# A change to a kernel

A Trainium2 kernel in raw Bass. Each change is traced through the code before it is run; then its result is given, and at the end why.

## The inputs

From the reference program:

~~~python
kernel_name = 'mk_rec_standalone_d1_rec_r8_170cd6'
~~~

The reference program's inputs, by name, type and shape:

~~~text
r_numerical: float32 [512, 13]
r_cat_features: int32 [512, 26]
L0_rec_emb_tables: float32 [26, 12500, 128]
L0_rec_bw0: float32 [16, 512]
L0_rec_bb0: float32 [512]
L0_rec_bw1: float32 [512, 256]
L0_rec_bb1: float32 [256]
L0_rec_bw2: float32 [256, 128]
L0_rec_bb2: float32 [128]
L0_rec_tw0: float32 [480, 1024]
L0_rec_tb0: float32 [1024]
L0_rec_tw1: float32 [1024, 1024]
L0_rec_tb1: float32 [1024]
L0_rec_tw2: float32 [1024, 512]
L0_rec_tb2: float32 [512]
L0_rec_tw3: float32 [512, 256]
L0_rec_tb3: float32 [256]
L0_rec_tw4: float32 [256, 1]
L0_rec_tb4: float32 [1]
~~~

## The kernel

This version passes the check below.

~~~python
from contextlib import ExitStack
import concourse.bass as bass
import numpy as np
from concourse import mybir
F32 = mybir.dt.float32
F32R = mybir.dt.float32r
I32 = mybir.dt.int32
U32 = mybir.dt.uint32
ALU = mybir.AluOpType
ACT = mybir.ActivationFunctionType
P = 128
B = 512
E = 128
T = 26
V = 12500
NF = T + 1
NUM_DENSE, PAD_DENSE = 13, 16
TILE = 128
TILES = B // TILE
HALF = 256
HALVES = B // HALF
TOP_PAD = 480
QUAD = 32
WIN = NF // 2
SLOTS = WIN + 1
KT = 4
BOTTOM = [(1, 4), (4, 2), (2, 1), (2, KT)]
TOP = [(KT, 8), (8, 8), (8, 4), (4, 2)]
LAYERS = BOTTOM + TOP + [(2, 1)]
TOP0, TOP1, TOP2, TOP3, LAST = range(len(BOTTOM), len(LAYERS))
BIAS_COLS = [sum(mt for _, mt in LAYERS[:n]) for n in range(len(LAYERS))]
BANK_TABLES = 4
BANKS = -(-T // BANK_TABLES)
GROUP = P // QUAD
DOT_ROWS = (GROUP - 1) * QUAD + NF
CHUNK = 8
CHUNKS = TILE // (GROUP * CHUNK)
W_RING = 4
W_AHEAD = W_RING - 1
ROW_RING = 36
PIECE = 1024
LOADS = [(0, m, 2) for m in range(0, 8, 2)] + [(1, m, 1) for m in range(8)] + [(2, m, 1) for m in range(4)] + [(3, 0, 2)]
def bank_tables(bank):
    return range(bank * BANK_TABLES, min(T, (bank + 1) * BANK_TABLES))
def order():
    groups, pieces, work = [], [], []
    def group(layer, m, at, n, split):
        piece = None
        if split:
            piece = len(pieces)
            pieces.append(dict(layer=layer, m=m, group=len(groups)))
        groups.append(dict(layer=layer, m=m, at=at, n=n, piece=piece,
                           split_result=layer == TOP1 or (split and layer < TOP3)))
        return ("group", len(groups) - 1)
    def layer(n, at, cols, split=False):
        return [group(n, m, at, cols, split) for m in range(LAYERS[n][1])]
    def banks(b):
        return [("bank", b * BANKS + j) for j in range(BANKS)]
    def chunks(b):
        return [("chunk", b * CHUNKS + c) for c in range(CHUNKS)]
    def between(main, side, places):
        out = []
        for at, x in enumerate(main):
            out += [y for y, p in zip(side, places) if p == at] + [x]
        return out + [y for y, p in zip(side, places) if p >= len(main)]
    def solo(tile):
        return layer(TOP0, tile * TILE, TILE) + layer(TOP1, tile * TILE, TILE)
    main = [x for n in range(len(BOTTOM)) for x in layer(n, 0, B)]
    work += between(main, banks(0)[0:5], BETWEEN_BOTTOM)
    work += [("first", 0)] + banks(0)[5:] + chunks(0)
    work += between(solo(0), [("first", 1)] + banks(1) + chunks(1), BETWEEN_TILE0)
    work += between(solo(1), [("piece", n) for n in range(W_AHEAD)] + [("first", 2)] + banks(2) + chunks(2), BETWEEN_TILE1)
    main = layer(TOP2, 0, HALF, True) + layer(TOP3, 0, HALF, True) + layer(LAST, 0, HALF)
    side = [("pairs", 2), ("first", 3)] + banks(3) + chunks(3) + [("pairs", 3)]
    work += between(main, side, BETWEEN_HALF0)
    for n in (TOP0, TOP1, TOP2, TOP3):
        work += layer(n, HALF, HALF, True)
    work += layer(LAST, HALF, HALF)
    return groups, pieces, work
BETWEEN_BOTTOM = [5, 5, 7, 9, 11]
BETWEEN_TILE0 = [0] + [0, 0, 5, 9, 11, 12, 13] + [14, 15, 15, 15]
BETWEEN_TILE1 = [1, 4, 7] + [0] + [0, 0, 3, 6, 9, 10, 11] + [12, 13, 14, 15]
BETWEEN_HALF0 = [0, 0] + [0, 0, 1, 1, 2, 3, 4] + [5, 5, 5, 5] + [6]
def dlrm(nc, cat, dense, emb, bottom_w, top_w, last_w, biases, last_bias, identity, b_mask, out):
    groups, pieces, work = order()
    n_bottom = sum(mt for _, mt in BOTTOM)
    def split_results(i):
        return sum(g["split_result"] for g in groups[:i])
    def writer(g, k, i):
        source = 1 if g["layer"] == 3 else g["layer"] - 1
        return max(n for n in range(i) if groups[n]["layer"] == source and groups[n]["m"] == k)
    ctx = ExitStack()
    with ctx:
        def sb(name, shape, dt=F32):
            return ctx.enter_context(nc.sbuf_tensor(name, shape, dt))
        def sem(name):
            return ctx.enter_context(nc.semaphore(name))
        cat_i = sb("cat_i", [P, TILES * T], I32)
        wrap = sb("wrap", [P, TILES * T])
        row_f = sb("row_f", [P, TILES * T])
        table_base = sb("table_base", [P, TILES * T], I32)
        row_index = sb("row_index", [P, TILES * T], U32)
        rows = sb("rows", [P, ROW_RING, E])
        ident = sb("ident", [P, P])
        mask = sb("mask", [P, WIN, CHUNK], U32)
        bias = sb("bias", [P, BIAS_COLS[LAST]])
        bias_last = sb("bias_last", [1, 1])
        feats = sb("feats", [P, QUAD, GROUP, QUAD])
        bottom_full = sb("bottom_full", [P, B])
        x_dense = bottom_full[0:PAD_DENSE, :]
        pairs = sb("pairs", [P, KT, B])
        pairs_hi = sb("pairs_hi", [P, KT, HALF], F32R)
        pairs_lo = sb("pairs_lo", [P, KT, HALF], F32R)
        plain = sb("plain", [P, 8 * TILE])
        logits = plain[0:1, 0:B]
        split_of = {n: [sb(f"top{n - TOP0}_{part}", [P, LAYERS[n][1] * HALF], F32R) for part in ("hi", "lo")]
                    for n in (TOP0, TOP1, TOP2)}
        full = sb("full", [P, 2, HALF])
        last_x = sb("last_x", [P, 2, HALF])
        raw = [sb(f"raw{n}", [P, mt * kt * P]) for n, (kt, mt) in enumerate(TOP)]
        raw_last = sb("raw_last", [P, 2])
        w_hi = sb("w_hi", [P, W_RING, PIECE], F32R)
        w_lo = sb("w_lo", [P, W_RING, PIECE], F32R)
        bottom_at = [sum(kt * mt * P for kt, mt in BOTTOM[:n]) for n in range(len(BOTTOM) + 1)]
        raw_bottom = raw[2]
        turned = ctx.enter_context(nc.psum_tensor("turned", [P, 2, BANK_TABLES, TILE], F32))
        dots = ctx.enter_context(nc.psum_tensor("dots", [P, 2, CHUNK, P], F32))
        acc = ctx.enter_context(nc.psum_tensor("acc", [P, 2, B], F32))
        cat_loaded, dense_loaded, bias_loaded = sem("cat_loaded"), sem("dense_loaded"), sem("bias_loaded")
        ident_loaded, mask_loaded = sem("ident_loaded"), sem("mask_loaded")
        bottom_loaded = [sem(f"bottom{n}_loaded") for n in range(len(BOTTOM))]
        top_loaded = [sem(f"top{n}_{m}_loaded") for n, m, _ in LOADS]
        last_loaded, bias_last_loaded = sem("last_loaded"), sem("bias_last_loaded")
        gathered = [sem(f"gathered{u}") for u in range(TILES * BANKS)]
        stored = sem("stored")
        base_ready = sem("base_ready")
        index_step = sem("index_step")
        zeroed = sem("zeroed")
        w_hi_ready, w_lo_ready = sem("w_hi_ready"), sem("w_lo_ready")
        group_done = sem("group_done")
        taken = sem("taken")
        lo_ready = sem("lo_ready")
        bank_turned = sem("bank_turned")
        even_moved, odd_moved = sem("even_moved"), sem("odd_moved")
        first_moved = sem("first_moved")
        chunk_done = sem("chunk_done")
        a_moved = sem("a_moved")
        b_moved = sem("b_moved")
        pairs_hi_ready, pairs_lo_ready = sem("pairs_hi_ready"), sem("pairs_lo_ready")
        def result(i):
            g = groups[i]
            layer, m, at, n = g["layer"], g["m"], g["at"], g["n"]
            if g["split_result"]:
                return full[:, split_results(i) % 2, 0:n]
            if layer == 2:
                return bottom_full[:, :]
            if layer in (0, 3):
                return pairs[:, m, :]
            if layer in (1, TOP0):
                return plain[:, m * n:(m + 1) * n]
            assert layer == TOP3
            return last_x[:, m, :]
        def split_result(g):
            hi, lo = split_of[g["layer"]]
            c = g["m"] * HALF + g["at"] % HALF
            return hi[:, c:c + g["n"]], lo[:, c:c + g["n"]]
        def plain_x(g, k):
            layer, at, n = g["layer"], g["at"], g["n"]
            if layer == 0:
                return x_dense
            if layer in (1, TOP0):
                return pairs[:, k, at:at + n]
            if layer == LAST:
                return last_x[:, k, :]
            return plain[:, k * n:(k + 1) * n]
        def split_x(g, k):
            if g["layer"] == TOP0:
                return pairs_hi[:, k, :], pairs_lo[:, k, :]
            hi, lo = split_of[g["layer"] - 1]
            return hi[:, k * HALF:(k + 1) * HALF], lo[:, k * HALF:(k + 1) * HALF]
        def weights(layer, m):
            kt = LAYERS[layer][0]
            if layer < len(BOTTOM):
                at = bottom_at[layer] + m * kt * P
                return raw_bottom[0:PAD_DENSE if layer == 0 else P, at:at + kt * P]
            if layer == LAST:
                return raw_last[:, :]
            return raw[layer - TOP0][:, m * kt * P:(m + 1) * kt * P]
        def weights_loaded(eng, layer, m):
            if layer < len(BOTTOM):
                eng.wait_ge(bottom_loaded[layer], 16)
            elif layer == LAST:
                eng.wait_ge(last_loaded, 16)
            else:
                load = next(x for x, (n, first, count) in enumerate(LOADS)
                            if n == layer - TOP0 and first <= m < first + count)
                eng.wait_ge(top_loaded[load], 16)
        block = ctx.enter_context(nc.Block())
        @block.sync
        def _(sp):
            sp.dma_start(cat_i[:, :], cat).then_inc(cat_loaded, 16)
            sp.wait_ge(zeroed, 1)
            sp.dma_start(x_dense[0:NUM_DENSE, :], dense).then_inc(dense_loaded, 16)
            for n in range(len(BOTTOM)):
                parts = PAD_DENSE if n == 0 else P
                c = slice(bottom_at[n], bottom_at[n + 1])
                sp.dma_start(raw_bottom[0:parts, c], bottom_w[0:parts, c]).then_inc(bottom_loaded[n], 16)
                if n == 0:
                    sp.dma_start(bias[:, :], biases).then_inc(bias_loaded, 16)
            sp.dma_start(ident[:, :], identity).then_inc(ident_loaded, 16)
            sp.dma_start(mask[:, :, :], b_mask).then_inc(mask_loaded, 16)
            for x, (n, m, count) in enumerate(LOADS):
                if x >= 2:
                    sp.wait_ge(gathered[x - 2], 16 * len(bank_tables((x - 2) % BANKS)))
                if (n, m) == (2, 0):
                    sp.wait_ge(group_done, n_bottom)
                size = TOP[n][0] * P
                c = slice(m * size, (m + count) * size)
                sp.dma_start(raw[n][:, c], top_w[n][:, c]).then_inc(top_loaded[x], 16)
            sp.dma_start(raw_last[:, :], last_w).then_inc(last_loaded, 16)
            sp.dma_start(bias_last[:, :], last_bias).then_inc(bias_last_loaded, 16)
            sp.wait_ge(taken, len(groups))
            sp.dma_start(out, logits).then_inc(stored, 16)
            sp.wait_ge(stored, 16)
        @block.gpsimd
        def _(pool):
            nc.gpsimd.iota(table_base[:, :].rearrange("p (b t) -> p b t", b=TILES),
                           pattern=[[0, TILES], [V, T]], base=0, channel_multiplier=0).then_inc(base_ready, 1)
            pool.wait_ge(index_step, 3)
            for b in range(TILES):
                for j in range(BANKS):
                    last = b * T + max(bank_tables(j)) - ROW_RING
                    if last >= 0:
                        pool.wait_ge(bank_turned, last // T * BANKS + last % T // BANK_TABLES + 1)
                    for t in bank_tables(j):
                        c = b * T + t
                        pool.indirect_dma_start(
                            rows[:, c % ROW_RING, :], None, emb,
                            bass.IndirectOffsetOnAxis(ap=row_index[:, c:c + 1], axis=0),
                        ).then_inc(gathered[b * BANKS + j], 16)
        @block.tensor
        def _(pe):
            def plain_group(i):
                g = groups[i]
                kt = LAYERS[g["layer"]][0]
                w = weights(g["layer"], g["m"])
                cols = P if g["layer"] < LAST else 1
                weights_loaded(pe, g["layer"], g["m"])
                if g["layer"] == 0:
                    pe.wait_ge(dense_loaded, 16)
                if i >= 2:
                    pe.wait_ge(taken, i - 1)
                if g["layer"] == TOP0:
                    pe.wait_ge(b_moved, (g["at"] // TILE + 1) * CHUNKS)
                for k in range(kt):
                    if g["m"] == 0 and g["layer"] not in (0, TOP0):
                        pe.wait_ge(taken, writer(g, k, i) + 1)
                    mm = pe.matmul(acc[0:cols, i % 2, 0:g["n"]], w[:, k * cols:(k + 1) * cols], plain_x(g, k),
                                   start=k == 0, stop=k == kt - 1)
                mm.then_inc(group_done, 1)
            def split_group(i):
                g = groups[i]
                kt = LAYERS[g["layer"]][0]
                slot = g["piece"] % W_RING
                pe.wait_ge(w_hi_ready, g["piece"] + 1)
                pe.wait_ge(w_lo_ready, g["piece"] + 1)
                pe.wait_ge(taken, i - 1)
                if g["layer"] == TOP0:
                    pe.wait_ge(pairs_hi_ready, 2)
                    pe.wait_ge(pairs_lo_ready, 2)
                for k in range(kt):
                    hi, lo = split_x(g, k)
                    wh = w_hi[:, slot, k * P:(k + 1) * P]
                    wl = w_lo[:, slot, k * P:(k + 1) * P]
                    if g["m"] == 0 and g["layer"] > TOP0:
                        pe.wait_ge(taken, writer(g, k, i) + 1)
                    pe.matmul(acc[:, i % 2, 0:HALF], wh, hi, start=k == 0, stop=False)
                    pe.matmul(acc[:, i % 2, 0:HALF], wl, hi, start=False, stop=False)
                    if g["m"] == 0 and g["layer"] > TOP0:
                        pe.wait_ge(lo_ready, split_results(writer(g, k, i) + 1))
                    mm = pe.matmul(acc[:, i % 2, 0:HALF], wh, lo, start=False, stop=k == kt - 1)
                mm.then_inc(group_done, 1)
            def bank(u):
                b, j = divmod(u, BANKS)
                pe.wait_ge(gathered[u], 16 * len(bank_tables(j)))
                if u == 0:
                    pe.wait_ge(ident_loaded, 16)
                if u >= 2:
                    pe.wait_ge(odd_moved if u % 2 else even_moved, u // 2)
                for t in bank_tables(j):
                    tr = pe.transpose(turned[:, u % 2, t % BANK_TABLES, :], rows[:, (b * T + t) % ROW_RING, :], ident[:, :])
                tr.then_inc(bank_turned, 1)
            def chunk(n):
                b, c = divmod(n, CHUNKS)
                if c == 0:
                    done = (b + 1) * BANKS
                    pe.wait_ge(even_moved, (done + 1) // 2)
                    pe.wait_ge(odd_moved, done // 2)
                    pe.wait_ge(first_moved, b + 1)
                if n >= 2:
                    pe.wait_ge(b_moved, n - 1)
                for x in range(CHUNK):
                    i = c * CHUNK + x
                    mm = pe.matmul(dots[0:DOT_ROWS, n % 2, x, 0:GROUP * NF],
                                   feats[:, i, :, :].rearrange("p s f -> p (s f)")[:, 0:DOT_ROWS], feats[:, i, :, 0:NF],
                                   start=True, stop=True)
                mm.then_inc(chunk_done, 1)
            for what, *n in work:
                if what == "group" and groups[n[0]]["piece"] is None:
                    plain_group(*n)
                elif what == "group":
                    split_group(*n)
                elif what == "bank":
                    bank(*n)
                elif what == "chunk":
                    chunk(*n)
        @block.scalar
        def _(act):
            def split_piece(n):
                if n >= len(pieces):
                    return
                p = pieces[n]
                size = LAYERS[p["layer"]][0] * P
                weights_loaded(act, p["layer"], p["m"])
                if n >= W_RING:
                    act.wait_ge(group_done, pieces[n - W_RING]["group"] + 1)
                    act.wait_ge(w_lo_ready, n - W_RING + 1)
                nc.scalar.copy(w_hi[:, n % W_RING, 0:size], weights(p["layer"], p["m"])).then_inc(w_hi_ready, 1)
            def take(i):
                g = groups[i]
                n = g["n"]
                if g["piece"] is not None:
                    split_piece(g["piece"] + W_AHEAD)
                act.wait_ge(group_done, i + 1)
                if g["layer"] == LAST:
                    act.wait_ge(bias_last_loaded, 16)
                    nc.scalar.activation(logits[:, g["at"]:g["at"] + n], acc[0:1, i % 2, 0:n],
                                         ACT.Identity, bias=bias_last[:, 0:1]).then_inc(taken, 1)
                    return
                if i == 0:
                    act.wait_ge(bias_loaded, 16)
                col = BIAS_COLS[g["layer"]] + g["m"]
                if g["split_result"]:
                    if split_results(i) >= 2:
                        act.wait_ge(lo_ready, split_results(i) - 1)
                    nc.scalar.activation(split_result(g)[0], acc[:, i % 2, 0:n], ACT.Relu, bias=bias[:, col:col + 1])
                nc.scalar.activation(result(i), acc[:, i % 2, 0:n], ACT.Relu, bias=bias[:, col:col + 1])\
                  .then_inc(taken, 1)
            def move_bank(u):
                b, j = divmod(u, BANKS)
                if u % 2:
                    return
                if b > 0:
                    act.wait_ge(chunk_done, b * CHUNKS)
                act.wait_ge(bank_turned, u + 1)
                if u == 0:
                    act.wait_ge(zeroed, 2)
                w = len(bank_tables(j))
                f = 1 + j * BANK_TABLES
                nc.scalar.copy(feats[:, :, :, f:f + w].rearrange("d i s n -> d n s i"),
                               turned[:, u % 2, 0:w, :].rearrange("d n (s i) -> d n s i", s=GROUP))\
                  .then_inc(even_moved, 1)
            def move_chunk(n):
                b, c = divmod(n, CHUNKS)
                act.wait_ge(chunk_done, n + 1)
                for s in range(GROUP):
                    src = dots[QUAD * s:QUAD * s + NF, n % 2, :, s * NF:(s + 1) * NF].rearrange("p i c -> p c i")
                    at = b * TILE + s * QUAD + c * CHUNK
                    for q in range(3):
                        nc.scalar.copy(pairs[QUAD * q:QUAD * q + NF, :, at:at + CHUNK], src[:, q * KT:(q + 1) * KT, :])
                    nc.scalar.copy(pairs[QUAD * 3:QUAD * 3 + NF, 0, at:at + CHUNK], src[:, 3 * KT, :])
                    nc.scalar.copy(pairs[QUAD * 3:QUAD * 3 + WIN, 1, at:at + CHUNK], src[0:WIN, NF - 1, :])\
                      .then_inc(a_moved, 1)
            def split_pairs(b):
                act.wait_ge(b_moved, (b + 1) * CHUNKS)
                c = b % 2 * TILE
                nc.scalar.copy(pairs_hi[:, :, c:c + TILE], pairs[:, :, b * TILE:(b + 1) * TILE]).then_inc(pairs_hi_ready, 1)
            for what, *n in work:
                if what == "group":
                    take(*n)
                elif what == "pairs":
                    split_pairs(*n)
                elif what == "bank":
                    move_bank(*n)
                elif what == "chunk":
                    move_chunk(*n)
                elif what == "piece":
                    split_piece(*n)
        @block.vector
        def _(dve):
            def lo_piece(n):
                if n >= len(pieces):
                    return
                p = pieces[n]
                size = LAYERS[p["layer"]][0] * P
                if n >= W_RING:
                    dve.wait_ge(group_done, pieces[n - W_RING]["group"] + 1)
                dve.wait_ge(w_hi_ready, n + 1)
                nc.vector.tensor_tensor(w_lo[:, n % W_RING, 0:size], weights(p["layer"], p["m"]),
                                        w_hi[:, n % W_RING, 0:size].bitcast(F32), ALU.subtract)\
                  .then_inc(w_lo_ready, 1)
            def lo_result(i):
                g = groups[i]
                if g["piece"] is not None:
                    lo_piece(g["piece"] + W_AHEAD)
                if g["split_result"]:
                    hi, lo = split_result(g)
                    dve.wait_ge(taken, i + 1)
                    nc.vector.tensor_tensor(lo, result(i), hi.bitcast(F32), ALU.subtract).then_inc(lo_ready, 1)
            def indices():
                dve.wait_ge(cat_loaded, 16)
                nc.vector.tensor_scalar(wrap[:, :], cat_i[:, :], 0.0, float(V), ALU.is_lt, ALU.mult).then_inc(index_step, 1)
                dve.wait_ge(index_step, 1)
                nc.vector.scalar_tensor_tensor(out=row_f[:, :], in0=cat_i[:, :], scalar=float(V - 1), in1=wrap[:, :],
                                               op0=ALU.min, op1=ALU.add).then_inc(index_step, 1)
                dve.wait_ge(base_ready, 1)
                dve.wait_ge(index_step, 2)
                nc.vector.scalar_tensor_tensor(out=row_index[:, :], in0=row_f[:, :], scalar=0.0, in1=table_base[:, :],
                                               op0=ALU.max, op1=ALU.add).then_inc(index_step, 1)
            def move_first(b):
                if b > 0:
                    dve.wait_ge(chunk_done, b * CHUNKS)
                dve.wait_ge(taken, n_bottom)
                nc.vector.tensor_copy(feats[:, :, :, 0].rearrange("d i s -> d s i"),
                                      bottom_full[:, b * TILE:(b + 1) * TILE].rearrange("d (s i) -> d s i", s=GROUP))\
                  .then_inc(first_moved, 1)
            def move_bank(u):
                b, j = divmod(u, BANKS)
                if u % 2 == 0:
                    return
                if b > 0:
                    dve.wait_ge(chunk_done, b * CHUNKS)
                dve.wait_ge(bank_turned, u + 1)
                w = len(bank_tables(j))
                f = 1 + j * BANK_TABLES
                nc.vector.tensor_copy(feats[:, :, :, f:f + w].rearrange("d i s n -> d n s i"),
                                      turned[:, u % 2, 0:w, :].rearrange("d n (s i) -> d n s i", s=GROUP))\
                  .then_inc(odd_moved, 1)
            def move_chunk(n):
                b, c = divmod(n, CHUNKS)
                if n == 0:
                    dve.wait_ge(mask_loaded, 16)
                for s in range(GROUP):
                    dve.wait_ge(a_moved, n * GROUP + s + 1)
                    src = dots[QUAD * s:QUAD * s + NF, n % 2, :, s * NF + WIN:(s + 1) * NF].rearrange("p i c -> p c i")
                    at = b * TILE + s * QUAD + c * CHUNK
                    for q in range(P // QUAD):
                        w = min(KT, WIN - q * KT)
                        last = nc.vector.copy_predicated(
                            pairs[QUAD * q:QUAD * q + NF, 0:w, at:at + CHUNK],
                            mask[QUAD * q:QUAD * q + NF, q * KT:q * KT + w, :],
                            src[:, q * KT:q * KT + w, :])
                last.then_inc(b_moved, 1)
            def lo_pairs(b):
                dve.wait_ge(pairs_hi_ready, b - 1)
                c = b % 2 * TILE
                nc.vector.tensor_tensor(pairs_lo[:, :, c:c + TILE], pairs[:, :, b * TILE:(b + 1) * TILE],
                                        pairs_hi[:, :, c:c + TILE].bitcast(F32), ALU.subtract)\
                  .then_inc(pairs_lo_ready, 1)
            nc.vector.memset(x_dense, 0.0).then_inc(zeroed, 1)
            indices()
            nc.vector.memset(feats[:, :, :, NF:QUAD], 0.0).then_inc(zeroed, 1)
            for what, *n in work:
                if what == "group":
                    lo_result(*n)
                elif what == "pairs":
                    lo_pairs(*n)
                elif what == "first":
                    move_first(*n)
                elif what == "bank":
                    move_bank(*n)
                elif what == "chunk":
                    move_chunk(*n)
                elif what == "piece":
                    lo_piece(*n)
def first_top_rows():
    rows = np.full((KT, P), -1)
    free = np.ones((KT, P), bool)
    pair = {}
    for at, (i, j) in enumerate(zip(*np.triu_indices(NF, k=1))):
        pair[i, j] = pair[j, i] = E + at
    for k in range(SLOTS):
        t, q = k % KT, k // KT
        for r in range(NF if k < WIN else WIN):
            free[t, QUAD * q + r] = False
            c = NF - 1 if k == WIN else k if k < r <= k + WIN else k + WIN
            if r != k:
                rows[t, QUAD * q + r] = pair[r, c]
    places = np.argwhere(free)
    for n, (t, p) in zip([*range(E), TOP_PAD - 1], places):
        rows[t, p] = n
    assert sorted(rows[rows >= 0]) == list(range(TOP_PAD))
    return rows
def by_output_tile(w, kt):
    n = w.shape[1]
    return np.ascontiguousarray(w.reshape(kt, P, n // P, P).transpose(1, 2, 0, 3).reshape(P, -1))
def kernel(**inputs):
    import concourse.bacc as bacc
    from concourse.bass_utils import run_bass_kernel_spmd
    a = {k.replace("L0_rec_", ""): np.asarray(v) for k, v in inputs.items()}
    nc = bacc.Bacc("TRN2", target_bir_lowering=False, num_devices=1)
    arrays = {}
    def dram(name, x):
        arrays[name] = np.ascontiguousarray(x)
        return nc.dram_tensor(name, x.shape, mybir.dt.from_np(x.dtype), kind="ExternalInput").ap()
    rows = first_top_rows().ravel()
    tw0 = np.zeros((KT * P, a["tw0"].shape[1]), np.float32)
    tw0[rows >= 0] = a["tw0"][rows[rows >= 0]]
    tops = [tw0] + [a[f"tw{n}"] for n in (1, 2, 3)]
    is_bottom = (rows >= 0) & (rows < E)
    bw3 = np.zeros((a["bw2"].shape[0], KT * P), np.float32)
    bw3[:, is_bottom] = a["bw2"][:, rows[is_bottom]]
    bb3 = np.zeros(KT * P, np.float32)
    bb3[is_bottom] = a["bb2"][rows[is_bottom]]
    bw0 = np.zeros((P, BOTTOM[0][1] * P), np.float32)
    bw0[0:PAD_DENSE] = a["bw0"]
    bottom_w = np.concatenate([bw0, by_output_tile(a["bw1"], 4), by_output_tile(a["bw2"], 2), by_output_tile(bw3, 2)],
                              axis=1)
    biases = [a["bb0"], a["bb1"], a["bb2"], bb3, a["tb0"], a["tb1"], a["tb2"], a["tb3"]]
    b_mask = np.ones((P, WIN, CHUNK), np.uint32)
    for q in range(P // QUAD):
        for k in range(WIN):
            b_mask[QUAD * q + k + 1:QUAD * q + k + 1 + WIN, k] = 0
    args = [
        dram("cat", a["r_cat_features"].reshape(TILES, TILE, T).transpose(1, 0, 2).reshape(TILE, TILES * T)),
        dram("dense", a["r_numerical"].T),
        dram("emb", a["emb_tables"].reshape(T * V, E)),
        dram("bottom_w", bottom_w),
        [dram(f"top_w{n}", by_output_tile(w, TOP[n][0])) for n, w in enumerate(tops)],
        dram("last_w", a["tw4"].reshape(2, P).T),
        dram("biases", np.concatenate([x.reshape(-1, P).T for x in biases], axis=1)),
        dram("last_bias", a["tb4"].reshape(1, 1)),
        dram("identity", np.eye(P, dtype=np.float32)),
        dram("b_mask", b_mask),
    ]
    out = nc.dram_tensor("out", (B, 1), F32, kind="ExternalOutput").ap()
    dlrm(nc, *args, out.rearrange("b o -> o b"))
    r = run_bass_kernel_spmd(nc, [arrays], core_ids=[0])
    return r.results[0]["out"]
~~~

## The check

Each version is built for the chip and then run in the instruction-level simulator with its race detector on. The run must end, and the outputs must be finite and agree with the reference within bounds. A version can fail by a data race, a semaphore race, a deadlock, NaN or inf, wrong values, a read of memory that it has not written, or a refusal by the build. The simulator fills memory that was never written with NaN and refuses most reads of bytes that still belong to an earlier tile.

## Change 1, to the kernel above

~~~diff
--- before.py
+++ after.py
@@ -54,33 +54,31 @@
         return ("group", len(groups) - 1)
     def layer(n, at, cols, split=False):
         return [group(n, m, at, cols, split) for m in range(LAYERS[n][1])]
-    def banks(b):
-        return [("bank", b * BANKS + j) for j in range(BANKS)]
-    def chunks(b):
-        return [("chunk", b * CHUNKS + c) for c in range(CHUNKS)]
-    def between(main, side, places):
-        out = []
-        for at, x in enumerate(main):
-            out += [y for y, p in zip(side, places) if p == at] + [x]
-        return out + [y for y, p in zip(side, places) if p >= len(main)]
-    def solo(tile):
-        return layer(TOP0, tile * TILE, TILE) + layer(TOP1, tile * TILE, TILE)
     main = [x for n in range(len(BOTTOM)) for x in layer(n, 0, B)]
-    work += between(main, banks(0)[0:5], BETWEEN_BOTTOM)
-    work += [("first", 0)] + banks(0)[5:] + chunks(0)
-    work += between(solo(0), [("first", 1)] + banks(1) + chunks(1), BETWEEN_TILE0)
-    work += between(solo(1), [("piece", n) for n in range(W_AHEAD)] + [("first", 2)] + banks(2) + chunks(2), BETWEEN_TILE1)
-    main = layer(TOP2, 0, HALF, True) + layer(TOP3, 0, HALF, True) + layer(LAST, 0, HALF)
-    side = [("pairs", 2), ("first", 3)] + banks(3) + chunks(3) + [("pairs", 3)]
-    work += between(main, side, BETWEEN_HALF0)
+    for tile in range(2):
+        main += layer(TOP0, tile * TILE, TILE) + layer(TOP1, tile * TILE, TILE)
+    main += layer(TOP2, 0, HALF, True) + layer(TOP3, 0, HALF, True) + layer(LAST, 0, HALF)
     for n in (TOP0, TOP1, TOP2, TOP3):
-        work += layer(n, HALF, HALF, True)
-    work += layer(LAST, HALF, HALF)
+        main += layer(n, HALF, HALF, True)
+    main += layer(LAST, HALF, HALF)
+    side = []
+    for b, (first, banks, chunks, pairs) in enumerate(TILE_PLACES):
+        side.append((first, ("first", b)))
+        side += [(at, ("bank", b * BANKS + j)) for j, at in enumerate(banks)]
+        side += [(at, ("chunk", b * CHUNKS + c)) for c, at in enumerate(chunks)]
+        side += [(at, ("pairs", b)) for at in pairs]
+    side += [(at, ("piece", n)) for n, at in enumerate(PIECE_PLACES)]
+    side.sort(key=lambda x: x[0])
+    for at, x in enumerate(main):
+        work += [y for place, y in side if place == at] + [x]
     return groups, pieces, work
-BETWEEN_BOTTOM = [5, 5, 7, 9, 11]
-BETWEEN_TILE0 = [0] + [0, 0, 5, 9, 11, 12, 13] + [14, 15, 15, 15]
-BETWEEN_TILE1 = [1, 4, 7] + [0] + [0, 0, 3, 6, 9, 10, 11] + [12, 13, 14, 15]
-BETWEEN_HALF0 = [0, 0] + [0, 0, 1, 1, 2, 3, 4] + [5, 5, 5, 5] + [6]
+TILE_PLACES = [
+    (14, [5, 5, 7, 9, 10, 10, 14], [14, 14, 14, 14], []),
+    (14, [14, 14, 19, 23, 25, 26, 27], [28, 29, 29, 29], []),
+    (30, [30, 30, 33, 36, 39, 40, 41], [42, 43, 44, 45], [46]),
+    (46, [46, 46, 47, 47, 48, 49, 50], [51, 51, 51, 51], [52]),
+]
+PIECE_PLACES = [31, 34, 37]
 def dlrm(nc, cat, dense, emb, bottom_w, top_w, last_w, biases, last_bias, identity, b_mask, out):
     groups, pieces, work = order()
     n_bottom = sum(mt for _, mt in BOTTOM)
~~~

### Trace

Step 1. The diff, hunk by hunk.
- Inside `order()`, the helpers `banks`, `chunks`, `between` and `solo` go.
- `main` becomes one list of all groups: bottom, two solo tiles, half 0, half 1.
- `side` is built from `TILE_PLACES` (first, bank, chunk, pairs) and `PIECE_PLACES`, sorted by place, and merged before `main[place]`.
- The four `BETWEEN_*` lists, with places relative to each section, become absolute places. No buffer, shape or semaphore line changes. Only the order of `work` can differ, and all three compute engines walk it.

Step 2. Are the groups numbered as before? `BOTTOM = [(1, 4), (4, 2), (2, 1), (2, KT)]` gives mt 4, 2, 1, 4, so 11 groups, numbers 0 to 10. Solo tile 0 follows: TOP0 is 11..18, TOP1 is 19..26. Solo tile 1 is 27..42. Half 0 has TOP2 at 43..46, TOP3 at 47..48 and LAST at 49. Half 1 has TOP0 at 50..57, TOP1 at 58..65, TOP2 at 66..69, TOP3 at 70..71 and LAST at 72. That makes 73 groups. The old code called `group` in the same order, so `writer`, `split_results` and the piece numbers keep their values.

Step 3. Is any side item dropped by the merge? The loop tests `place == at` for at in 0..72, and the largest place is 52. Every item is emitted once. The sort is stable and keyed on place only, so banks and chunks stay in ascending order. The local names `banks`, `chunks` and `pairs` are now loop variables, and nothing calls them as functions any more.

Step 4. Old absolute positions against new ones.
- Old tile 0: banks 0,1 before group 5, bank 2 before 7, bank 3 before 9, then bank 4, first 0, banks 5 and 6 and chunks 0..3, all before group 11.
- New tile 0: banks at 5, 5, 7, 9, 10, 10, 14, first at 14, chunks at 14, 14, 14, 14.
- Old tile 1: first and two banks before 11, later banks before 16, 20, 22, 23, 24, chunks before 25, 26, 26, 26. New: 14, 14, 14, 19, 23, 25, 26, 27, then 28, 29, 29, 29.
- Old tile 2: first before 27, chunks before 39..42. New: 30 and 42..45.
- Old half 0: pairs 2 before 43. New: 46.

Nearly every place is three higher than the translation with 11 bottom groups. The new numbers fit a bottom part of 14 groups, but this one has 11. The question is whether three groups of slack exist.

Step 5. Tensor queue near group 11. The new `work` there reads: bank 4, bank 5, group 10, group 11, group 12, group 13, first 0, bank 6, chunk 0..3, first 1, banks 7 and 8, group 14.

Group 11 has layer TOP0, m 0, at 0, and `piece` None, so it takes `plain_group(11)`. That function issues:
- `weights_loaded`, which needs `top_loaded[0]`. Load x = 0 has no gathered wait, so it arrives.
- `pe.wait_ge(taken, 10)`, met by groups 0..9.
- `pe.wait_ge(b_moved, (g["at"] // TILE + 1) * CHUNKS)` = `b_moved >= 4`.

Step 6. Who increments `b_moved`? Only `last.then_inc(b_moved, 1)` in the vector `move_chunk(n)`, once per chunk. Before it stands `dve.wait_ge(a_moved, n * GROUP + s + 1)`. For n = 0, s = 0 that needs `a_moved >= 1`. `a_moved` rises only in the scalar `move_chunk`, after `act.wait_ge(chunk_done, n + 1)`, so `chunk_done >= 1`. `chunk_done` rises only from the tensor `chunk(n)`, whose first call now stands after groups 11, 12 and 13 in the same tensor stream. `b_moved` is therefore 0 when the tensor engine waits for 4, and the chunk matmuls that would raise it sit behind that wait.

Step 7. Could the tensor engine pass the wait by reordering? The Trainium skill's TensorE page gives a reorder window in which only weight loads are pulled ahead of matmuls in flight, while matmuls start and complete in program order. A semaphore wait in the engine's own stream is not passed by later chunk matmuls, so the cycle stands.

Step 8. Does the run reach group 11, or does something stop it earlier? Bank 4 waits `even_moved >= 2`, met by the scalar moves of banks 0 and 2, placed at 5 and 7. Bank 5 waits `odd_moved >= 2`, met by the vector moves of banks 1 and 3. The gathers for banks 0..5 fill row slots 0..23, all first uses of the 36-slot ring, with no pool wait. Group 10 waits `taken >= 9`, and the scalar engine reaches `take(8)` without needing anything later. Its own move of bank 4 waits `bank_turned >= 5`, given by a bank earlier in the tensor stream. Group 10 completes.

Step 9. State of the others once the tensor engine stops. Scalar finishes `take(10)`, then waits in `take(11)` on `group_done >= 12`, which stays at 11. Vector passes `lo_result(11..13)` with no instruction, does `move_first(0)` with `taken >= 11` met, then waits in `move_chunk(0)` on `a_moved >= 1`. Pool runs on until a gather's ring slot needs `bank_turned >= 7`, while the count is 6. Sync ends at latest on `taken >= 73`. None of these can raise `b_moved`.

Step 10. Is there a race or unwritten read before that point? Moving bank 5 ahead of group 10 touches `turned` slot 1 under `odd_moved`, and its copy goes into `feats` under `bank_turned >= 6`. Tile 0 feature moves need no chunk wait, since nothing has read `feats` yet. The `acc` rotation is unchanged. `move_first(0)` reads `bottom_full` after `taken >= 11`. PSUM holds `turned` in 2 banks, `dots` in 4 and `acc` in 2, with no sharing. Nothing fails there.

Step 11. The later places, briefly. Group 27 (TOP0, at 128) waits `b_moved >= 8`, but chunks 5..7 are placed at 29, again behind it: a second cycle of the same form. `pairs` 2 at 46 falls after TOP2's first groups, which is harmless next to these, because the halt at group 11 comes first.

Step 12. Weighing. The build's operands and shapes are unchanged, so a refusal on those grounds has no source. The cycle at group 11 (tensor waits `b_moved >= 4`, chunks 0..3 queued behind) is certain on every schedule and is met before anything else. The forecast is a deadlock.

Verdict before the run: it deadlocks (chance of passing: 2 in 100).

### Result

The version deadlocked.

~~~text
DeadlockException: Deadlock detected!
simulate(): machine quiescent with 45 timeline(s) still parked — deadlock:
  core 0 I-1829: parked on SemWait { wait: SyncWait { sync_type: semaphore, id: 162, ant_name: Some("group_done"), wait_mode: sem_ge_imm, wait_value: Some(12), wait_reg: None }, receive_overhead_ns: 8 }
  core 0 I-2529: parked on SemWait { wait: SyncWait { sync_type: semaphore, id: 170, ant_name: Some("a_moved"), wait_mode: sem_ge_imm, wait_value: Some(1), wait_reg: None }, receive_overhead_ns: 7 }
[cut]
~~~

## Trying a fix

Steps 4 to 6 found it: the parked wait `group_done` 12 is `take(11)`, and `a_moved` 1 is vector `move_chunk(0)`. From tile 0's 14 onward, places assume 14 bottom groups. Subtracting three also mends chunks before 27, pairs 3 before 50, and the piece places. The message is cut.

~~~diff
--- before.py
+++ after.py
@@ -74,10 +74,10 @@
     return groups, pieces, work
 TILE_PLACES = [
-    (14, [5, 5, 7, 9, 10, 10, 14], [14, 14, 14, 14], []),
-    (14, [14, 14, 19, 23, 25, 26, 27], [28, 29, 29, 29], []),
-    (30, [30, 30, 33, 36, 39, 40, 41], [42, 43, 44, 45], [46]),
-    (46, [46, 46, 47, 47, 48, 49, 50], [51, 51, 51, 51], [52]),
+    (11, [5, 5, 7, 9, 10, 10, 11], [11, 11, 11, 11], []),
+    (11, [11, 11, 16, 20, 22, 23, 24], [25, 26, 26, 26], []),
+    (27, [27, 27, 30, 33, 36, 37, 38], [39, 40, 41, 42], [43]),
+    (43, [43, 43, 44, 44, 45, 46, 47], [48, 48, 48, 48], [49]),
 ]
-PIECE_PLACES = [31, 34, 37]
+PIECE_PLACES = [28, 31, 34]
 def dlrm(nc, cat, dense, emb, bottom_w, top_w, last_w, biases, last_bias, identity, b_mask, out):
     groups, pieces, work = order()
~~~

Chunks 0..3 now precede group 11, chunks 4..7 group 27, and pairs 3 group 50, so every producer stands before its waiter. Stable sorting keeps tile 0's chunks ahead of first 1, and pairs 2 ahead of first 3. From group 11 on the order matches the passing kernel. The remaining risk is banks 4 and 5 before group 10, but their waits are met by banks 0 to 3, and their copies touch only their own feature columns. Chance of passing: 96 in 100.

The patched version passed the check.

The run confirms that with the lower places it ends with no deadlock or race and values within bounds; it was not run on a chip. The patch cures the fault by order alone, with no new wait, and keeps the single list of absolute places. Only banks 4 and 5 still stand one group earlier than in the original. The places for tiles 1 to 3 and the pieces were not tested alone. The piece places had not been at fault: 31, 34 and 37 already stood before group 43, the first that uses a piece.

## Why change 1 failed

The deciding rule comes from the code: an in-order stream must not hold a wait ahead of the work in that same stream which, through the other engines, satisfies it. Before the change, `chunks(0)` was added to `work` before `solo(0)`, so no group number had to be counted. The tensor engine's own wait for `b_moved` 4 is not among the printed lines; it follows from the code and the two parked waits that are printed. The Trainium skill's TensorE page lets only weight loads move ahead of matmuls, which complete in program order, so a chip would hang too (not run).

The trace in hindsight. Steps 5 and 6 decided it. One detail in step 9 is false: Pool waits on "`bank_turned >= 7`, while the count is 6". Tile 2's gathers ask for 5, then 6, then for bank 2 `last` = 52 + 11 - 36 = 27, which gives 1 * 7 + 0 + 1 = 8. The first unmet wait is for 8. Step 11's second cycle at group 27 is real by the code (not run); the patched version lacks it, with chunks 4 to 7 at 25 and 26. Step 11 missed a third: group 50 needs `pairs_hi_ready` 2, yet `pairs` 3 stood at 52, behind the scalar engine's `take(50)`, which waits for that very group; the patched version has it at 49.

To carry over. When relative positions in a shared work order become absolute ones, recount the group numbers and check that no item that feeds a group's wait stands behind that wait in the same stream, or behind another engine's wait on that group's result.
